# Moving the D·x skip term of the Mamba output from a TensorE diagonal matmul to a ScalarE write into the y PSUM bank

A Trainium2 kernel in raw Bass, reviewed for correctness before it was run.

## The reference

~~~python
import numpy as np
import jax
import jax.numpy as jnp
def _softmax(x, axis=-1):
    return jax.nn.softmax(x, axis=axis)
def _gelu(x):
    return jax.nn.gelu(x, approximate=True)
def _silu(x):
    return jax.nn.silu(x)
def _sigmoid(x):
    return jax.nn.sigmoid(x)
def _layernorm(x, axis=-1, eps=1e-05):
    m = jnp.mean(x, axis=axis, keepdims=True)
    v = jnp.var(x, axis=axis, keepdims=True)
    return (x - m) / jnp.sqrt(v + eps)
def _scatter_add(tgt, idx, src, axis=0):
    return tgt.at[idx].add(src)
def _segment_sum(src, seg, n):
    return jax.ops.segment_sum(src, seg, n)
kernel_name = 'mk_conv_seq_d2_conv_nchw192_r2_2932e1'
def setup_inputs(seed: int=0):
    np.random.seed(seed)
    _w = jnp.asarray
    def _rec_inputs():
        import jax
        import jax.numpy as jnp
        _gk = jax.random.key(seed)
        x = -0.0002221 + 1 * jax.random.normal(jax.random.fold_in(_gk, 1), (8, 96, 64, 64), jnp.float32)
        return x
    x = _rec_inputs()
    def _L0_conv_setup():
        import jax, jax.numpy as jnp
        import numpy as np
        B, C, H, W = (8, 96, 64, 64)
        E, HID, TOP_K = (4, 192, 2)
        key = jax.random.key(seed)
        ks = jax.random.split(key, 5)
        sn = lambda k, sh, sc: jax.random.normal(k, sh, jnp.float32) * sc
        return {'x': jax.random.normal(ks[0], (B, C, H, W), jnp.float32), 'router_w': sn(ks[1], (E, C), C ** (-0.5)), 'router_b': jnp.zeros((E,), jnp.float32), 'fc1_w': sn(ks[2], (E, HID, C), C ** (-0.5)), 'fc1_b': jnp.zeros((E, HID), jnp.float32), 'fc2_w': sn(ks[3], (E, C, HID), HID ** (-0.5)), 'fc2_b': jnp.zeros((E, C), jnp.float32), 'scale': jnp.array([0.1], jnp.float32)}
    _L0_conv_all = _L0_conv_setup()
    _L0_conv_in = {k: v for k, v in _L0_conv_all.items() if k in ('router_w', 'router_b', 'fc1_w', 'fc1_b', 'fc2_w', 'fc2_b', 'scale')}
    del _L0_conv_all
    def _L1_conv_setup():
        import jax, jax.numpy as jnp
        import numpy as np
        D_MODEL = 96
        D_STATE = 16
        D_CONV = 4
        EXPAND = 2
        D_INNER = EXPAND * D_MODEL
        DT_RANK = (D_MODEL + 15) // 16
        B_SZ, H_IMG, W_IMG = (4, 32, 32)
        LN_EPS = 1e-05
        def _mamba(x, W_in, conv_w, conv_b, W_xproj, W_dt, b_dt, A_log, D, W_out):
            Bb, L, _ = x.shape
            xz = x @ W_in
            xr, z = jnp.split(xz, 2, axis=-1)
            xc = jnp.transpose(xr, (0, 2, 1))
            xc = jax.lax.conv_general_dilated(xc, conv_w[:, None, :], (1,), [(D_CONV - 1, 0)], dimension_numbers=('NCH', 'OIH', 'NCH'), feature_group_count=D_INNER)
            xr = jax.nn.silu(jnp.transpose(xc + conv_b[None, :, None], (0, 2, 1)))
            dbl = xr @ W_xproj
            dt = jax.nn.softplus(dbl[..., :DT_RANK] @ W_dt + b_dt)
            Bm = dbl[..., DT_RANK:DT_RANK + D_STATE]
            Cm = dbl[..., DT_RANK + D_STATE:]
            A = -jnp.exp(A_log)
            def step(h, inp):
                dt_t, B_t, C_t, x_t = inp
                h = jnp.exp(dt_t[:, :, None] * A) * h + (dt_t * x_t)[:, :, None] * B_t[:, None, :]
                y_t = jnp.einsum('ben,bn->be', h, C_t)
                return (h, y_t)
            h0 = jnp.zeros((Bb, D_INNER, D_STATE), x.dtype)
            xs = (dt.transpose(1, 0, 2), Bm.transpose(1, 0, 2), Cm.transpose(1, 0, 2), xr.transpose(1, 0, 2))
            _, ys = jax.lax.scan(step, h0, xs)
            y = ys.transpose(1, 0, 2) + xr * D
            y = y * jax.nn.silu(z)
            return y @ W_out
        key = jax.random.key(seed)
        ks = jax.random.split(key, 8)
        s = lambda k, shape, sc: jax.random.normal(k, shape, jnp.float32) * sc
        dt_bias = float(np.log(np.expm1(0.01)))
        return {'x': jax.random.normal(ks[0], (B_SZ, D_MODEL, H_IMG, W_IMG), jnp.float32), 'gamma': jnp.ones((D_MODEL,), jnp.float32), 'beta': jnp.zeros((D_MODEL,), jnp.float32), 'W_in': s(ks[1], (D_MODEL, 2 * D_INNER), 0.05), 'conv_w': s(ks[2], (D_INNER, D_CONV), 0.3), 'conv_b': jnp.zeros((D_INNER,), jnp.float32), 'W_xproj': s(ks[3], (D_INNER, DT_RANK + 2 * D_STATE), 0.05), 'W_dt': s(ks[4], (DT_RANK, D_INNER), 0.1), 'b_dt': jnp.full((D_INNER,), dt_bias, jnp.float32), 'A_log': jnp.log(jnp.tile(jnp.arange(1, D_STATE + 1, dtype=jnp.float32), (D_INNER, 1))), 'D': jnp.ones((D_INNER,), jnp.float32), 'W_out': s(ks[5], (D_INNER, D_MODEL), 0.05)}
    _L1_conv_all = _L1_conv_setup()
    _L1_conv_in = {k: v for k, v in _L1_conv_all.items() if k in ('gamma', 'beta', 'W_in', 'conv_w', 'conv_b', 'W_xproj', 'W_dt', 'b_dt', 'A_log', 'D', 'W_out')}
    del _L1_conv_all
    return {'x': x, 'L0_conv_router_w': _L0_conv_in['router_w'], 'L0_conv_router_b': _L0_conv_in['router_b'], 'L0_conv_fc1_w': _L0_conv_in['fc1_w'], 'L0_conv_fc1_b': _L0_conv_in['fc1_b'], 'L0_conv_fc2_w': _L0_conv_in['fc2_w'], 'L0_conv_fc2_b': _L0_conv_in['fc2_b'], 'L0_conv_scale': _L0_conv_in['scale'], 'L1_conv_gamma': _L1_conv_in['gamma'], 'L1_conv_beta': _L1_conv_in['beta'], 'L1_conv_W_in': _L1_conv_in['W_in'], 'L1_conv_conv_w': _L1_conv_in['conv_w'], 'L1_conv_conv_b': _L1_conv_in['conv_b'], 'L1_conv_W_xproj': _L1_conv_in['W_xproj'], 'L1_conv_W_dt': _L1_conv_in['W_dt'], 'L1_conv_b_dt': _L1_conv_in['b_dt'], 'L1_conv_A_log': _L1_conv_in['A_log'], 'L1_conv_D': _L1_conv_in['D'], 'L1_conv_W_out': _L1_conv_in['W_out']}
def reference(x, L0_conv_router_w, L0_conv_router_b, L0_conv_fc1_w, L0_conv_fc1_b, L0_conv_fc2_w, L0_conv_fc2_b, L0_conv_scale, L1_conv_gamma, L1_conv_beta, L1_conv_W_in, L1_conv_conv_w, L1_conv_conv_b, L1_conv_W_xproj, L1_conv_W_dt, L1_conv_b_dt, L1_conv_A_log, L1_conv_D, L1_conv_W_out):
    import jax
    import jax.numpy as jnp
    def _L0_conv_ref(x, router_w, router_b, fc1_w, fc1_b, fc2_w, fc2_b, scale):
        import jax, jax.numpy as jnp
        import numpy as np
        B, C, H, W = (8, 96, 64, 64)
        E, HID, TOP_K = (4, 192, 2)
        b, c, h, w = x.shape
        e = router_w.shape[0]
        tokens = jnp.transpose(x, (0, 2, 3, 1)).reshape(b, h * w, c)
        logits = tokens @ router_w.T + router_b
        topv, topi = jax.lax.top_k(logits, TOP_K)
        wts = jax.nn.softmax(topv, axis=-1)
        gates = jnp.sum(jax.nn.one_hot(topi, e, dtype=tokens.dtype) * wts[..., None], axis=-2)
        out = jnp.zeros_like(tokens)
        for ei in range(e):
            hid = jax.nn.gelu(tokens @ fc1_w[ei].T + fc1_b[ei], approximate=False)
            y_e = hid @ fc2_w[ei].T + fc2_b[ei]
            out = out + gates[..., ei:ei + 1] * y_e
        out = jnp.transpose(out.reshape(b, h, w, c), (0, 3, 1, 2))
        return x + scale[0] * out
    def _L1_conv_ref(x, gamma, beta, W_in, conv_w, conv_b, W_xproj, W_dt, b_dt, A_log, D, W_out):
        import jax, jax.numpy as jnp
        import numpy as np
        D_MODEL = 96
        D_STATE = 16
        D_CONV = 4
        EXPAND = 2
        D_INNER = EXPAND * D_MODEL
        DT_RANK = (D_MODEL + 15) // 16
        B_SZ, H_IMG, W_IMG = (4, 32, 32)
        LN_EPS = 1e-05
        def _mamba(x, W_in, conv_w, conv_b, W_xproj, W_dt, b_dt, A_log, D, W_out):
            Bb, L, _ = x.shape
            xz = x @ W_in
            xr, z = jnp.split(xz, 2, axis=-1)
            xc = jnp.transpose(xr, (0, 2, 1))
            xc = jax.lax.conv_general_dilated(xc, conv_w[:, None, :], (1,), [(D_CONV - 1, 0)], dimension_numbers=('NCH', 'OIH', 'NCH'), feature_group_count=D_INNER)
            xr = jax.nn.silu(jnp.transpose(xc + conv_b[None, :, None], (0, 2, 1)))
            dbl = xr @ W_xproj
            dt = jax.nn.softplus(dbl[..., :DT_RANK] @ W_dt + b_dt)
            Bm = dbl[..., DT_RANK:DT_RANK + D_STATE]
            Cm = dbl[..., DT_RANK + D_STATE:]
            A = -jnp.exp(A_log)
            def step(h, inp):
                dt_t, B_t, C_t, x_t = inp
                h = jnp.exp(dt_t[:, :, None] * A) * h + (dt_t * x_t)[:, :, None] * B_t[:, None, :]
                y_t = jnp.einsum('ben,bn->be', h, C_t)
                return (h, y_t)
            h0 = jnp.zeros((Bb, D_INNER, D_STATE), x.dtype)
            xs = (dt.transpose(1, 0, 2), Bm.transpose(1, 0, 2), Cm.transpose(1, 0, 2), xr.transpose(1, 0, 2))
            _, ys = jax.lax.scan(step, h0, xs)
            y = ys.transpose(1, 0, 2) + xr * D
            y = y * jax.nn.silu(z)
            return y @ W_out
        Bb, C, Hh, Ww = x.shape
        x_flat = x.reshape(Bb, C, Hh * Ww).transpose(0, 2, 1)
        mu = x_flat.mean(-1, keepdims=True)
        var = ((x_flat - mu) ** 2).mean(-1, keepdims=True)
        x_norm = (x_flat - mu) * jax.lax.rsqrt(var + LN_EPS) * gamma + beta
        x_in = jnp.concatenate([x_norm, x_norm[:, ::-1]], axis=0)
        out2 = _mamba(x_in, W_in, conv_w, conv_b, W_xproj, W_dt, b_dt, A_log, D, W_out)
        out_fwd, out_rev = (out2[:Bb], out2[Bb:, ::-1])
        out = (out_fwd + out_rev) * 0.5 + x_flat
        return out.transpose(0, 2, 1).reshape(Bb, C, Hh, Ww)
    def _gn(v, G=32, eps=1e-05):
        B_, C_, H_, W_ = v.shape
        g = v.reshape(B_, G, C_ // G, H_, W_)
        m = jnp.mean(g, axis=(2, 3, 4), keepdims=True)
        s = jnp.var(g, axis=(2, 3, 4), keepdims=True)
        return ((g - m) / jnp.sqrt(s + eps)).reshape(v.shape)
    def _ln_c(v, eps=1e-06):
        m = jnp.mean(v, axis=1, keepdims=True)
        s = jnp.var(v, axis=1, keepdims=True)
        return (v - m) / jnp.sqrt(s + eps)
    def _ln_t(v, eps=1e-05):
        m = jnp.mean(v, axis=-1, keepdims=True)
        s = jnp.var(v, axis=-1, keepdims=True)
        return (v - m) / jnp.sqrt(s + eps)
    def _to_tokens(v):
        B_, C_, H_, W_ = v.shape
        return v.reshape(B_, C_, H_ * W_).transpose(0, 2, 1)
    def _from_tokens(t, like):
        B_, C_, H_, W_ = like.shape
        return t.transpose(0, 2, 1).reshape(B_, C_, H_, W_)
    x = _L0_conv_ref(x, L0_conv_router_w, L0_conv_router_b, L0_conv_fc1_w, L0_conv_fc1_b, L0_conv_fc2_w, L0_conv_fc2_b, L0_conv_scale)
    x = _L1_conv_ref(x, L1_conv_gamma, L1_conv_beta, L1_conv_W_in, L1_conv_conv_w, L1_conv_conv_b, L1_conv_W_xproj, L1_conv_W_dt, L1_conv_b_dt, L1_conv_A_log, L1_conv_D, L1_conv_W_out)
    return x
_drawn_inputs = setup_inputs
def setup_inputs(seed=0):
    import zlib
    import numpy as np
    out = dict(_drawn_inputs(seed))
    spreads = {'L0_conv_router_b': (0.0, 0.8),
     'L0_conv_fc1_b': (0.0, 0.8),
     'L0_conv_fc2_b': (0.0, 0.8),
     'L1_conv_gamma': (1.0, 0.6),
     'L1_conv_beta': (0.0, 0.8),
     'L1_conv_conv_b': (0.0, 0.783),
     'L1_conv_b_dt': (-4.600165843963623, 0.6),
     'L1_conv_D': (1.0, 0.6)}
    factors = {'L1_conv_W_xproj': 8.0, 'L1_conv_W_dt': 8.0, 'L1_conv_A_log': 8.0}
    for name, (base, spread) in spreads.items():
        noise = np.random.default_rng([zlib.crc32(name.encode()), seed]).standard_normal(out[name].shape)
        drawn = base * np.exp(spread * noise) if base else spread * noise
        out[name] = jnp.asarray(drawn.astype(out[name].dtype))
    for name, factor in factors.items():
        out[name] = (out[name] * factor).astype(out[name].dtype)
    return out
~~~

## The kernel before

This version passed the check below.

Parts that the change does not touch are left out, as marked.

~~~python
import concourse.bass as bass
from concourse import mybir
from contextlib import ExitStack
import numpy as np
IMGS, C, PIX = 8, 96, 4096
E, HID = 4, 192
DI, NST, RANK, TAPS = 192, 16, 6, 4
P = 128
CH = 512
NCH = PIX // CH
NT = DI * NST // P
HT = E * HID // P
GRP = 32
DR = DI - P
BLK = IMGS * PIX // P
WIN = CH + 2 * (TAPS - 1)
PADW = PIX + 2 * (TAPS - 1)
BODIES = 2 * NCH
LN_EPS = 1e-5
BATCH = 4
NB = NT // BATCH
QUADS = NST // 4
GROUPS = DI // GRP
LOW = 2
HIGH = NB - LOW
SLOTS = 5
RING = 3
LEAD = 2
BC = 2 * NST
# ... lines 30 to 35 left out
HIGH_SLOTS = ((0, 1, 2, 0), (1, 2, 0, 1))
# ... lines 37 to 64 left out
WB = 3
D_BANKS = [("D1", 1), ("D0", 2)]
# ... lines 67 to 81 left out
PRO_PIECE = ([("GT", 2)] + [(f"H{m}", m % 3) for m in range(HT)] + [(f"G{m}", 1 - m % 2) for m in range(HT)]
             + [("Y2", 2), ("MU", 2), ("VAR", 2)])
PRO_U = [("U0", 1), ("U1", 2)]
PRO_D = list(D_BANKS)
PRO_LAST = [("GT", 2)] + [(f"H{m}", m % 3) for m in range(HT)] + [(f"G{m}", 1 + m % 2) for m in range(HT)]
PRO = [count(PRO_PIECE, i) * (NCH - 1) + count(PRO_LAST, i) + 2 * count(PRO_U, i) + count(PRO_D, i) for i in range(WB)]
# ... lines 88 to 106 left out
PER_IMAGE = [sum(fills(run, i) for run in kinds()) for i in range(WB)]
# ... lines 108 to 138 left out
def moe_mamba(nc, A):
    f32, bf16 = mybir.dt.float32, mybir.dt.bfloat16
    ALU, ACT, AX = mybir.AluOpType, mybir.ActivationFunctionType, mybir.AxisListType
    ctx = ExitStack()
    with ctx:
        def sb(name, shape, dt=f32):
            return ctx.enter_context(nc.sbuf_tensor(name, shape, dt))
        def sem(name):
            return ctx.enter_context(nc.semaphore(name))
        def dram(name, shape):
            return nc.dram_tensor(name, shape, f32, kind="Internal").ap()
# ... lines 150 to 162 left out
        wr = sb("wr", [C, E])
        rb = sb("rb", [P, E])
        w_in = sb("w_in", [C, DI + 2 * P])
        w_g = sb("w_g", [C + 1, DI + 2 * P])
        gam = sb("gam", [C, 1])
        bet = sb("bet", [C, 1])
        w_u = sb("w_u", [C + 1, TAPS, DI])
        cb = [sb("cb0", [P, 1]), sb("cb1", [DR, 1])]
        wx = [sb("wx0", [P, RANK + BC]), sb("wx1", [DR, RANK + BC])]
        wxT = sb("wxT", [RANK, DI])
        wdt = sb("wdt", [RANK, DI])
        w_d = [sb("wd0", [P, DI + BC]), sb("wd1", [DR + 1, DI + BC])]
        araw = sb("araw", [P, NT])
        amat = sb("amat", [P, NT])
        mask = sb("mask", [P, 4])
        dvec = [sb("dv0", [P, 1]), sb("dv1", [DR, 1])]
        diag = [sb("dg0", [P, P]), sb("dg1", [DR, P])]
        wo0 = sb("wo0", [P, C])
        wo1 = sb("wo1", [P, C])
        red = sb("red", [P, GRP])
        gsel = sb("gsel", [3 * E, HT, P], bf16)
        ident = sb("ident", [P, P])
        identb = sb("identb", [P, P], bf16)
        mean = sb("mean", [C, C])
        centre = sb("centre", [C, C])
        konst = sb("konst", [P, 1])
        EPS = konst[:, 0:1]
        g3 = sb("g3", [P, BLK, 3 * E], bf16)
        gT = sb("gT", [3 * E, CH], bf16)
        xp = sb("xp", [C, CH])
        hid = sb("hid", [P, HT, CH])
        x2p = sb("x2p", [C, CH])
        xc = sb("xc", [C, CH])
        sq = sb("sq", [C, CH])
        xnp = sb("xnp", [C, CH])
        win = sb("win", [C + 1, 2, WIN])
        xr = [sb("xr0", [P, 2, CH]), sb("xr1", [DR + 1, 2, CH])]
        S = sb("S", [P, 3, CH])
        bc = sb("bc", [P, CH])
        lo = sb("lo", [P, 2 * LOW, CH])
        hi = sb("hi", [P, 2, 2 * HIGH, CH])
        bR = sb("bR", [P, 2, QUADS, CH])
        cR = sb("cR", [P, 2, QUADS, CH])
        X = sb("X", [P, SLOTS, BATCH, CH])
        carry = sb("carry", [P, NT])
        yf = sb("yf", [P, 2, CH])
        yb = sb("yb", [P, 2, CH])
        yr0 = sb("yr0", [P, CH])
        yr1 = sb("yr1", [P, 2, CH])
        sz0 = sb("sz0", [P, 2, CH])
        sz1 = sb("sz1", [P, 2, CH])
        xf = sb("xf", [C, CH])
        ps = [ctx.enter_context(nc.psum_tensor(f"ps{i}", [P, CH], f32)) for i in range(8)]
        p_a, p_b, p_y, p_w = ps[0:RING], ps[3], ps[4], ps[5:8]
        s_ld = sem("weights_loaded")
        s_cst = sem("setup_vector")
# ... lines 219 to 234 left out
        s_sbc = sem("bc_stored")
        s_lo = sem("low_replicated")
        s_hi = sem("high_replicated")
        s_b = sem("b_replicated")
        s_c = sem("c_replicated")
        s_pb = sem("b_in_psum")
        s_exp = sem("dA_ready")
        s_bl = sem("dBx_low_ready")
        s_bh = sem("dBx_high_ready")
        s_scan = sem("h_ready")
        s_seen = sem("batch_scanned")
        s_carry = sem("carry_ready")
        s_hc = sem("hC_ready")
        s_sum = sem("y_summed")
        s_ev = sem("y_evacuated")
        s_ys = [sem("forward_y_high_stored"), sem("forward_y_low_stored")]
        s_yl = [sem("forward_y_high_loaded"), sem("forward_y_low_loaded")]
        s_gelu = sem("gelu_done")
        s_win = [sem("window0_loaded"), sem("window1_loaded")]
        s_met = sem("waits_met")
        s_xp = sem("piece_loaded")
        s_sqr = sem("ln_square")
        s_rs = sem("ln_rstd")
        s_xn = sem("ln_done")
        s_x2s = sem("x2_stored")
        s_xns = sem("xn_stored")
        s_xf = sem("residual_loaded")
        s_out = sem("out_stored")
        s_tail = sem("last_chunk")
        block = ctx.enter_context(nc.Block())
        def body_number(img, q, rev, odd):
# ... lines 266 to 268 left out
        def piece_before(img, j):
            return (img, NCH - 1) if isinstance(j, int) and j == 0 else (next_image(img), j - 1)
        def finished(img, q, rev, odd):
            if rev:
                return img, chunk_of(q, rev, odd) + 1, img * NCH + q * 2 + odd - 1
            return img - 1, 0, img * NCH - 1
        def next_image(img):
            return (img + 1) % IMGS
        @block.sync
        def _(sp):
            def wait_alone(semaphore, value):
                sp.wait_ge(semaphore, value)
                sp.sem_inc(s_met, 1)
            loads = [
                (w1[:, :], A["w1T"]), (w2[:, :, :], A["w2T"]), (b1[:, :], A["b1"]), (b2f[:, :], A["b2"]),
                (wr[:, :], A["wrT"]), (w_in[:, :], A["w_in"]), (gam[:, :], A["gamma"]), (bet[:, :], A["beta"]),
                (cb[0][:, :], A["conv_b"][0:P, :]), (cb[1][:, :], A["conv_b"][P:DI, :]),
                (wx[0][:, :], A["w_x"][0:P, :]), (wx[1][:, :], A["w_x"][P:DI, :]), (wxT[:, :], A["w_xT"]),
                (wdt[:, :], A["w_dt"]), (w_d[1][DR:DR + 1, 0:DI], A["b_dt"].rearrange("c o -> o c")),
                (araw[:, :], A["a_log"]), (dvec[0][:, :], A["d"][0:P, :]), (dvec[1][:, :], A["d"][P:DI, :]),
                (wo0[:, :], A["w_out"][0:P, :]), (wo1[:, :], A["w_out_low"]),
                (red[:, :], A["c_red"]), (ident[:, :], A["c_ident"]), (mean[:, :], A["c_mean"]), (mask[:, :], A["c_mask"]),
                (X[:, 0, 0, :], A["c_perm"]),
                (hid[0:3 * E, 1, :], A["c_gate"][:, 0:CH]), (hid[0:3 * E, 2, 0:HT * P - CH], A["c_gate"][:, CH:HT * P]),
                (scl[:, :], A["scale"].partition_broadcast(P)), (rb[:, :], A["router_b"].partition_broadcast(P)),
                (hi[0:C + 1, 0, 0:2, :].rearrange("p a t -> p (a t)")[:, 0:TAPS * DI], A["conv_w"].partition_broadcast(C + 1)),
            ]
            for credit in (s_x2s, s_xns, s_out, s_sbc, *s_ys):
                sp.sem_inc(credit, 16)
            for credit in (s_slo, s_shi):
                sp.sem_inc(credit, 32)
            for out, src in loads:
                sp.dma_start(out, src).then_inc(s_ld, 16)
            assert len(loads) == N_LOADS
            with sp.Fori(0, IMGS) as i:
# ... lines 304 to 318 left out
            def load_window(image, chunk, par, pieces):
                if pieces is not None:
                    wait_alone(s_xns, pieces * 16 + 16)
                sp.dma_start(win[:, par, :], xn_d[bass.ds(image, 1), :, bass.ds(chunk * CH, WIN)].rearrange("o c t -> (o c) t")).then_inc(s_win[par], 16)
            def store_low(b, par):
                wait_alone(s_dtx[1], b + 1)
                sp.dma_start(lo_d[par, 0:DR, :], S[0:DR, 2, :]).then_inc(s_slo, 16)
                sp.dma_start(lo_d[par, DR:P, :], bc[0:DR, :]).then_inc(s_slo, 16)
            def store_bc(b, par):
                wait_alone(s_bc, b + 1)
                sp.dma_start(bc_d[par, :, :], bc[DR:DR + BC, :]).then_inc(s_sbc, 16)
            def store_high(b, par):
                wait_alone(s_dtx[0], b + 1)
# ... lines 332 to 382 left out
            def load_residual(img, chunk, f):
                wait_alone(s_x2s, (img + 1) * (NCH * 16) + 16)
                wait_alone(s_out, f * 16 + 16)
                sp.dma_start(xf[:, :], x2_d[bass.ds(img, 1), :, bass.ds(chunk * CH, CH)].rearrange("o c t -> (o c) t")).then_inc(s_xf, 16)
            def store_y(low, n, chunk):
                wait_alone(s_ev, n * 2 + (3 if low else 4))
                sp.dma_start(y_d[bass.ds(chunk, 1), low, :, :].rearrange("o p t -> (o p) t"), yf[:, low, :]).then_inc(s_ys[low], 16)
            def load_y(low, stored, chunk, after):
                wait_alone(s_ys[low], stored * 16 + 16)
                wait_alone(s_sum, after)
                sp.dma_start(yb[:, low, :], y_d[bass.ds(chunk, 1), low, :, :].rearrange("o p t -> (o p) t")).then_inc(s_yl[low], 16)
            def body(img, q, rev, odd, head, last, before, p0, u, even, ahead):
                fin = before == 1
                n, pc = body_number(img, q, rev, odd), piece_number(img, q, rev)
# ... lines 397 to 454 left out
        def _(pe):
            mm = nc.tensor.matmul
            pe.wait_ge(s_ld, 16 * N_LOADS)
            mm(ps[0][0:1, 0:DI + 2 * P], bet[:, :], w_in[:, :], start=True, stop=True).then_inc(s_setup_pe, 1)
            mm(ps[1][:, 0:DI], wxT[:, 0:P], wdt[:, :], start=True, stop=True).then_inc(s_setup_pe, 1)
            mm(ps[2][0:DR, 0:DI], wxT[:, P:DI], wdt[:, :], start=True, stop=True).then_inc(s_setup_pe, 1)
            for q in range(QUADS):
                last = mm(ps[3][:, NT * q:NT * q + NT], X[:, 0, 0, P * q:P * q + P], araw[:, :], start=True, stop=True)
# ... lines 463 to 465 left out
            with pe.Fori(0, IMGS) as i:
                for half in range(2):
                    pe.wait_ge(s_xl[half], i * 64 + 64)
                    pe.wait_ge(s_rc, i * 2 + half + 1)
                    for b in range(16):
                        last = mm(ps[6 + half][:, E * b:E * b + E], bR[0:C, half, b // 4, P * (b % 4):P * (b % 4) + P],
                                  wr[:, :], start=True, stop=True)
                    last.then_inc(s_rt, 1)
            def begin(u, name):
                bank, at = u.at[name]
                pe.wait_ge(s_pf[bank], at + 1)
                return p_w[bank]
            def ready(u, name, last):
                last.then_inc(s_pr[u.at[name][0]], 1)
            def gates_transposed(image, j, u):
# ... lines 481 to 486 left out
            def hidden(m, pc, u):
                if m == 0:
                    pe.wait_ge(s_xp, pc * 16 + 16)
                ready(u, f"H{m}", mm(begin(u, f"H{m}")[:, :], w1[:, P * m:P * m + P], xp[:, :], start=True, stop=True))
            def gate_rows(m, u, gt):
                if m == 0:
                    bank, at = gt.at["GT"]
                    pe.wait_ge(s_pf[bank], at + 2)
                ready(u, f"G{m}", mm(begin(u, f"G{m}")[:, :], gsel[:, m, :], gT[:, :], start=True, stop=True))
            def residual(u):
                mm(begin(u, "Y2")[0:C, :], ident[0:C, 0:C], xp[:, :], start=True, stop=False)
            def expert_out(m, u, gu):
                if gu is not None:
                    bank, at = gu.at[f"G{m}"]
                    pe.wait_ge(s_pf[bank], at + 2)
                mm(p_w[u.at["Y2"][0]][0:C, :], w2[:, m, :], hid[:, m, :], start=False, stop=False)
            def expert_bias(u):
                for s in range(3):
                    last = mm(p_w[u.at["Y2"][0]][0:C, :], b2s[:, s, :], gT[:, :], start=False, stop=(s == 2))
                ready(u, "Y2", last)
            def ln_mean(u):
                ready(u, "MU", mm(begin(u, "MU")[0:C, :], centre[:, :], x2p[:, :], start=True, stop=True))
            def ln_var(pc, u):
                pe.wait_ge(s_sqr, pc + 1)
                ready(u, "VAR", mm(begin(u, "VAR")[0:C, :], mean[:, :], sq[:, :], start=True, stop=True))
            def project(half, par, rev, u):
                out, a, m = begin(u, f"U{half}"), P * half, (P, DR)[half]
                for t in range(TAPS):
                    at = 2 * (TAPS - 1) - t if rev else t
                    last = mm(out[0:m, :], w_u[:, t, a:a + m], win[:, par, at:at + CH], start=(t == 0), stop=(t == TAPS - 1))
                ready(u, f"U{half}", last)
            def project_z(half, par, u):
                a = DI + P * half
                ready(u, f"Z{half}", mm(begin(u, f"Z{half}")[:, :], w_g[:, a:a + P], win[:, par, TAPS - 1:TAPS - 1 + CH],
                                        start=True, stop=True))
            def project_dt(par, x, u):
                for name in ("U0", "U1"):
                    bank, at = x.at[name]
                    pe.wait_ge(s_pf[bank], at + 2)
                outs = begin(u, "D1"), begin(u, "D0")
                for out, name, a, m in ((outs[0], "D1", P, DR + BC), (outs[1], "D0", 0, P)):
                    mm(out[0:m, :], w_d[0][:, a:a + m], xr[0][:, par, :], start=True, stop=False)
                    ready(u, name, mm(out[0:m, :], w_d[1][:, a:a + m], xr[1][:, par, :], start=False, stop=True))
            def y_begin(low, n, f, par):
                pe.wait_ge(s_ev, n * 2 + (2 if low else 3))
                mm(p_y[:, :], diag[low][:, :], xr[low][0:(P, DR)[low], par, :], start=True, stop=False, skip_group_check=True)
                if f is not None:
                    pe.wait_ge(s_yl[low], f * 16 + 16)
                    mm(p_y[:, :], ident[:, :], yb[:, low, :], start=False, stop=False, skip_group_check=True)
            def sum_states(n, s, par):
                pe.wait_ge(s_hc, n * NB + (s + 2))
                for j in range(BATCH):
                    last = mm(p_y[GRP * j:GRP * j + GRP, :], red[:, :], X[:, slot(par, s), j, :], start=False,
                              stop=(s in (LOW - 1, NB - 1)), skip_group_check=True)
                last.then_inc(s_sum, 1)
            def finish(u, n, f, par):
                pe.wait_ge(s_ev, n * 2 + 4)
                pe.wait_ge(s_xf, f * 16 + 16)
                out = begin(u, "OUT") if u is not None else p_b
                mm(out[0:C, :], ident[0:C, 0:C], xf[:, :], start=True, stop=False)
                mm(out[0:C, :], wo0[:, :], yr0[:, :], start=False, stop=False)
                last = mm(out[0:C, :], wo1[:, :], yr1[:, par, :], start=False, stop=True)
                if u is not None:
                    ready(u, "OUT", last)
                else:
                    last.then_inc(s_tail, 1)
            def first_layer(j, u):
# ... lines 554 to 556 left out
                for m in range(2):
                    gate_rows(m, u, u)
            pe.wait_ge(s_ready, 1)
            with pe.Fori(0, NCH - 1) as j:
                u = piece_uses(j)
                first_layer(j, u)
                residual(u)
                for m in range(HT):
                    expert_out(m, u, u)
                    if m + 2 < HT:
                        gate_rows(m + 2, u, u)
                expert_bias(u)
                ln_mean(u)
                ln_var(j, u)
            last_piece, first, second, rest, following = prologue_uses()
            first_layer(NCH - 1, last_piece)
            for m in range(2, HT):
                gate_rows(m, last_piece, last_piece)
            for m in (HT - 2, HT - 1):
                bank, at = last_piece.at[f"G{m}"]
                pe.wait_ge(s_pf[bank], at + 2)
            for par, u in ((0, first), (1, second)):
                pe.wait_ge(s_win[par], 16)
                for half in range(2):
                    project(half, par, 0, u)
            project_dt(0, first, rest)
            project_dt(1, second, following)
            def body(img, q, rev, odd, head, last, before, p0, u, even, ahead):
                fin = before == 1
                n, pc = body_number(img, q, rev, odd), piece_number(img, q, rev)
                par, nxt, j = odd, 1 - odd, q + (NCH // 2) * rev
                nrev = (rev == 1) != (last and odd == 1)
                urev = (rev == 1) != last
                nimg = next_image(img)
                f = img * NCH + q * 2 + odd if rev else None
                windows = (img * (BODIES // 2) + q + ((NCH // 2) * rev + 2)) * 16
                if odd:
# ... lines 594 to 596 left out
                else:
                    residual(u)
                    for m in range(3):
                        expert_out(m, u, None)
                    if before is not None:
                        sum_states(n - 1, NB - 2, nxt)
                    expert_out(3, u, None)
                    expert_out(4, u, None)
                    if before is not None:
                        sum_states(n - 1, NB - 1, nxt)
                    expert_out(5, u, None)
                    expert_bias(u)
                y_begin(1, n, f, par)
# ... lines 610 to 625 left out
                gate_rows(rows + 1, u, even)
                pe.wait_ge(s_win[par], windows)
                project(0, par, urev, u)
                gate_rows(rows + 2, u, even)
# ... lines 630 to 643 left out
        def _(act):
            A_ = nc.scalar.activation
            for credit in (*s_pf, s_bh):
                act.sem_inc(credit, 1)
            act.sem_inc(s_ev, 2)
            act.wait_ge(s_setup_pe, 3)
            A_(w_g[C:C + 1, :], ps[0][0:1, 0:DI + 2 * P], ACT.Copy).then_inc(s_setup_act, 1)
            A_(w_d[0][:, 0:DI], ps[1][:, 0:DI], ACT.Copy).then_inc(s_setup_act, 1)
            A_(w_d[1][0:DR, 0:DI], ps[2][0:DR, 0:DI], ACT.Copy).then_inc(s_setup_act, 1)
            act.wait_ge(s_gm, 1)
            A_(amat[:, :], amat[:, :], ACT.Exp).then_inc(s_setup_act, 1)
            eg = X[:, 0, 0:2, :]
            act.wait_ge(s_gm, 2)
            A_(eg, eg, ACT.Exp).then_inc(s_ge, 1)
            act.wait_ge(s_ready, 1)
            def begin(u, name):
                bank, at = u.at[name]
                act.wait_ge(s_pr[bank], at + 1)
                return p_w[bank]
            def free(u, name, ins):
# ... lines 664 to 672 left out
            def copy_x2(u, pc):
                out = begin(u, "Y2")
                act.wait_ge(s_x2s, pc * 16 + 16)
                free(u, "Y2", A_(x2p[:, :], out[0:C, :], ACT.Copy))
            def ln_centred(u, pc):
                out = begin(u, "MU")
                act.wait_ge(s_xn, pc + 1)
                A_(sq[:, :], out[0:C, :], ACT.Square).then_inc(s_sqr, 1)
                free(u, "MU", A_(xc[:, :], out[0:C, :], ACT.Copy))
            def copy_out(u):
                free(u, "OUT", A_(xf[:, :], begin(u, "OUT")[0:C, :], ACT.Copy))
            def ln_rstd(u, pc):
                out = begin(u, "VAR")
                free(u, "VAR", A_(sq[:, :], out[0:C, :], ACT.Ln, bias=EPS[0:C, :]))
                bank, at = u.at["VAR"]
                act.wait_ge(s_pf[bank], at + 2)
                A_(sq[:, :], sq[:, :], ACT.Exp, scale=-0.5).then_inc(s_rs, 1)
            def silu_x(u, par):
                begin(u, "U1")
                for k, m in enumerate((P, DR)):
                    free(u, f"U{k}", A_(xr[k][0:m, par, :], begin(u, f"U{k}")[0:m, :], ACT.Silu, bias=cb[k][:, :]))
            def silu_z(u, zpar):
                for k, sz in ((1, sz1), (0, sz0)):
                    free(u, f"Z{k}", A_(sz[:, zpar, :], begin(u, f"Z{k}")[:, :], ACT.Silu))
            LOG = (S[:, 0, :], S[0:DR, 2, :])
            ROWS_OF = (P, DR)
            def softplus_start(k, u, b):
                act.wait_ge((s_shi, s_slo)[k], b * 32 + 32)
                A_(LOG[k], begin(u, f"D{k}")[0:ROWS_OF[k], :], ACT.Abs).then_inc(s_sp[k], 1)
                act.wait_ge(s_sp[k], b * 3 + 1)
                A_(LOG[k], LOG[k], ACT.Exp, scale=-1.0).then_inc(s_sp[k], 1)
            def softplus_log(k, b):
                act.wait_ge(s_sp[k], b * 3 + 2)
                A_(LOG[k], LOG[k], ACT.Ln, bias=1.0).then_inc(s_sp[k], 1)
            def copy_bc(u, b):
                act.wait_ge(s_sbc, b * 16 + 16)
                A_(bc[DR:DR + BC, :], p_w[u.at["D1"][0]][DR:DR + BC, :], ACT.Copy).then_inc(s_bc, 1)
            def copy_b(n, h, par):
                if h == 0:
                    act.wait_ge(s_b, n * 64 + 64)
                act.wait_ge(s_bh, n * HIGH + (h + 1))
                A_(p_b[:, :], bR[:, par, h, :], ACT.Copy).then_inc(s_pb, 1)
            def exp_dA(n, i, par):
                if i == 0:
                    act.wait_ge(s_lo, n * 64 + 64)
                if i == LOW * BATCH:
                    act.wait_ge(s_hi, n * 64 + 64)
                act.wait_ge(s_scan, n * NT + (i - RING + 1 + 8))
                _, group = tile(i)
                dt = lo[:, group - HIGH, :] if i < LOW * BATCH else hi[:, par, group, :]
                A_(p_a[i % RING][:, :], dt, ACT.Exp, scale=amat[:, column(i):column(i) + 1]).then_inc(s_exp, 1)
            def evacuate(n, low, f):
                act.wait_ge(s_ys[low], f * 16 + 16)
                act.wait_ge(s_sum, n * NB + (NB + (LOW if low else NB)))
                A_(yf[:, low, :], p_y[:, :], ACT.Copy).then_inc(s_ev, 1)
            with act.Fori(0, NCH - 1) as j:
                u = piece_uses(j)
                copy_gates(u)
                gelu(u, range(HT))
                copy_x2(u, j)
                ln_centred(u, j)
                ln_rstd(u, j)
            last_piece, first, second, rest, _ = prologue_uses()
            copy_gates(last_piece)
            gelu(last_piece, range(HT))
            silu_x(first, 0)
            silu_x(second, 1)
            main_tables()
            for k in (1, 0):
                softplus_start(k, rest, 0)
                if k == 1:
                    copy_bc(rest, 0)
                softplus_log(k, 0)
            for i in range(LEAD):
                exp_dA(0, i, 0)
            def body(img, q, rev, odd, head, last, before, p0, u, even, ahead):
                n, pc = body_number(img, q, rev, odd), piece_number(img, q, rev)
                par, nxt = odd, 1 - odd
                nrev = (rev == 1) != (last and odd == 1)
                for i in range(NT):
                    if i + LEAD < NT:
                        exp_dA(n, i + LEAD, par)
                    else:
                        exp_dA(n + 1, i + LEAD - NT, nxt)
                    if i == 0:
                        softplus_start(1, u, n + 1)
                    if i == 1:
                        copy_bc(u, n + 1)
                        softplus_log(1, n + 1)
                    if i == 2:
                        softplus_start(0, u, n + 1)
                    if i == 3:
                        softplus_log(0, n + 1)
                    if i == 5 and before == 0:
                        evacuate(n - 1, 0, img * NCH + (NCH - 1 if rev else q * 2 + odd - 1))
                    if i == 5:
                        copy_b(n, 0, par)
                    if i == 6 and not odd:
                        copy_x2(u, pc - 1)
                    if i == 7 and not odd:
                        ln_centred(u, pc - 1)
                    if i == 8:
                        if before == 1:
                            copy_out(u)
                        copy_b(n, 1, par)
                    if i == 9 and not odd:
                        copy_gates(u)
                    if i == 10 and not odd:
                        ln_rstd(u, pc - 1)
                    if i == 11:
                        gelu(u, range(3, 6) if odd else range(3))
                    if i == 12:
                        copy_b(n, 2, par)
                    if i == 13 and not rev:
                        evacuate(n, 1, img * NCH + q * 2 + odd)
                    if i == 16:
                        copy_b(n, 3, par)
                    if i == 19:
                        silu_x(u, par)
                        if nrev:
                            silu_z(u, nxt)
                        main_tables()
            bodies(act, body)
            act.wait_ge(s_tail, 1)
            A_(xf[:, :], p_b[0:C, :], ACT.Copy).then_inc(s_tail, 1)
        @block.vector
        def _(dve):
            V = nc.vector
            dve.sem_inc(s_scan, 8)
            dve.sem_inc(s_rc, 2)
            step = [0]
# ... lines 804 to 807 left out
            dve.wait_ge(s_ld, 16 * N_LOADS)
            link(V.memset(konst[:, 0:1], LN_EPS))
            link(V.tensor_tensor(centre[:, :], ident[0:C, 0:C], mean[:, :], ALU.subtract))
            link(V.tensor_copy(gsel[:, 0:4, :], hid[0:3 * E, 1, :].rearrange("p (r c) -> p r c", r=4)))
            link(V.tensor_copy(gsel[:, 4:6, :], hid[0:3 * E, 2, 0:2 * P].rearrange("p (r c) -> p r c", r=2)))
            link(V.tensor_copy(identb[:, :], ident[:, :]))
            link(V.tensor_scalar(w2[:, :, :], w2[:, :, :], scl[:, :], None, ALU.mult))
            link(V.tensor_scalar(b2f[:, :], b2f[:, :], scl[0:3 * E, :], None, ALU.mult))
            link(V.tensor_copy(b2s[:, 0, :], b2f[:, :]))
            link(V.tensor_tensor(b2r[:, :], b2f[:, :], b2s[:, 0, :], ALU.subtract))
            link(V.tensor_copy(b2s[:, 1, :], b2r[:, :]))
            link(V.tensor_tensor(b2s[:, 2, :], b2r[:, :], b2s[:, 1, :], ALU.subtract))
            link(V.tensor_scalar(w_g[0:C, :], w_in[:, :], gam[:, :], None, ALU.mult))
            link(V.tensor_scalar(wo0[:, :], wo0[:, :], 0.5, None, ALU.mult))
            link(V.tensor_scalar(wo1[:, :], wo1[:, :], 0.5, None, ALU.mult))
            link(V.memset(diag[1][:, :], 0.0))
            link(V.memset(w_d[1][DR:DR + 1, DI:DI + BC], 0.0))
            link(V.memset(xr[1][DR:DR + 1, :, :], 1.0))
            for k in range(2):
                m = (P, DR)[k]
                link(V.tensor_scalar(diag[k][:, 0:m], ident[0:m, 0:m], dvec[k][:, :], None, ALU.mult))
                for half in range(2):
                    link(V.tensor_copy(w_d[k][0:m, DI + NST * half:DI + NST * half + NST].rearrange("p (k q) -> p k q", k=4),
                                       wx[k][:, RANK + NST * half:RANK + NST * half + NST].rearrange("p (q k) -> p k q", k=4)))
            dve.wait_ge(s_setup_pe, 4)
            spread = X[:, 1, 0, 0:QUADS * NT].rearrange("p (i c) -> p i c", c=4)
            link(V.tensor_tensor(spread, ps[3][:, 0:QUADS * NT].rearrange("p (i c) -> p i c", c=4),
                                 mask[:, :].unsqueeze(1).to_broadcast([P, NT, 4]), ALU.mult))
            V.reduce_sum(amat[:, :], spread, AX.X).then_inc(s_gm, 1)
            dve.wait_ge(s_setup_act, 4)
            link(V.tensor_scalar(amat[:, :], amat[:, :], -1.0, None, ALU.mult))
            cw = hi[0:C + 1, 0, 0:2, :].rearrange("p a t -> p (a t)")[:, 0:TAPS * DI].rearrange("p (k c) -> p k c", k=TAPS)
            for k in range(TAPS):
                link(V.tensor_tensor(w_u[:, k, :], w_g[:, 0:DI], cw[:, k, :], ALU.mult))
            link(V.memset(hi[0:C + 1, 1, 0, 0:TAPS - 1], 0.0))
            link(V.memset(hi[0:1, 1, 2:4, :], 1.0))
# ... lines 844 to 857 left out
            for j in range(E):
# ... lines 859 to 862 left out
                if j < E - 1:
                    k = E - 1 - j
                    link(V.tensor_tensor(cmp_[:, :, j + 1:E], lj.to_broadcast([P, BLK, k]), lg[:, :, j + 1:E], ALU.is_ge))
                    link(V.tensor_tensor(rank[:, :, j + 1:E], rank[:, :, j + 1:E], cmp_[:, :, j + 1:E], ALU.add))
            link(V.tensor_scalar(rank, rank, 1.5, None, ALU.is_lt))
            link(V.reduce_max(mx, lg, AX.X))
            V.tensor_tensor(eg, lg, mx.unsqueeze(2).to_broadcast([P, BLK, E]), ALU.subtract).then_inc(s_gm, 1)
# ... lines 870 to 889 left out
            LOG = (S[:, 0, :], S[0:DR, 2, :])
            ROWS_OF = (P, DR)
# ... lines 892 to 895 left out
            def times_b(n, h, par):
# ... lines 897 to 902 left out
                V.tensor_tensor(X[:, slot(par, s), :, :], hi[:, par, HIGH:2 * HIGH, :],
                                p_b[:, :].unsqueeze(1).to_broadcast([P, BATCH, CH]), ALU.mult).then_inc(s_bh, 1)
            def scan(n, i, rev, par, head):
                s, j = divmod(i, BATCH)
# ... lines 907 to 915 left out
                if rev:
                    a, h = a[:, ::-1], h[:, ::-1]
                V.tensor_tensor_scan(h, a, h, 0.0 if head else carry[:, i:i + 1], ALU.mult, ALU.add).then_inc(s_scan, 1)
            def gate_y(n, low, zpar):
                dve.wait_ge(s_sum, n * NB + (NB + (LOW if low else NB)))
                V.tensor_tensor(yr1[:, zpar, :] if low else yr0[:, :], p_y[:, :], (sz1 if low else sz0)[:, zpar, :], ALU.mult).then_inc(s_ev, 1)
            with dve.Fori(0, NCH - 1) as j:
                u = piece_uses(j)
# ... lines 924 to 928 left out
            for k in (1, 0):
                make_dt(k, rest, 0)
            def body(img, q, rev, odd, head, last, before, p0, u, even, ahead):
                fin = before == 1
                n, pc = body_number(img, q, rev, odd), piece_number(img, q, rev)
# ... lines 934 to 951 left out
        def _(pool):
            G = nc.gpsimd
# ... lines 954 to 956 left out
            def normalise(pc):
                pool.wait_ge(s_rs, pc + 1)
                pool.wait_ge(s_xns, pc * 16 + 16)
                G.tensor_tensor(xnp[:, :], xc[:, :], sq[:, :], ALU.mult).then_inc(s_xn, 1)
            DT, DTX, ROWS_OF = (S[:, 0, :], S[0:DR, 2, :]), (S[:, 1, :], bc[0:DR, :]), (P, DR)
            def times_x(k, u, par):
                bank, at = u.at[f"D{k}"]
                pool.wait_ge(s_pf[bank], at + 2)
                G.tensor_tensor(DTX[k], DT[k], xr[k][0:ROWS_OF[k], par, :], ALU.mult).then_inc(s_dtx[k], 1)
            def quads(t, par, s):
                if s < LOW:
# ... lines 968 to 972 left out
            def times_b(n, s, par):
# ... lines 974 to 978 left out
                G.tensor_tensor(batch(par, s), lo[:, LOW:2 * LOW, :].unsqueeze(1).to_broadcast([P, 2, 2, CH]),
                                quads(bR, par, s), ALU.mult).then_inc(s_bl, 1)
            def times_c(n, s, par, rev):
                if s == 0:
# ... lines 983 to 986 left out
                pool.wait_ge(s_carry, n * NB + (s + 2))
                G.tensor_tensor(batch(par, s), batch(par, s), quads(cR, par, s), ALU.mult).then_inc(s_hc, 1)
            with pool.Fori(0, NCH - 1) as j:
                normalise(j)
# ... lines 991 to 993 left out
            for s in range(LOW):
                times_b(0, s, 0)
            def body(img, q, rev, odd, head, last, before, p0, u, even, ahead):
                n, pc = body_number(img, q, rev, odd), piece_number(img, q, rev)
                par, nxt = odd, 1 - odd
# ... lines 999 to 1011 left out
N_LOADS = 30
# ... lines 1013 to 1015 left out
def kernel(**inputs):
# ... lines 1017 to 1020 left out
    laid = {
# ... lines 1022 to 1025 left out
        "b2": np.tile(a[L0 + "fc2_b"], (3, 1)),
# ... lines 1027 to 1046 left out
    for name, v in laid.items():
        v = np.ascontiguousarray(v)
        arrays[f"in_{name}"] = v
        A[name] = nc.dram_tensor(f"in_{name}", v.shape, mybir.dt.from_np(v.dtype), kind="ExternalInput").ap()
    A["out"] = nc.dram_tensor("out", [IMGS, C, PIX], mybir.dt.float32, kind="ExternalOutput").ap()
# ... lines 1052 to 1055 left out
~~~

## The change

Each half-body used to start its y accumulation with a full-size fp32 matmul by a diagonal matrix of D. This version relieves TensorE: ScalarE writes D·x straight into the y bank with a per-partition scale, and the state-sum matmuls add onto it. One opening matmul in the prologue marks the whole bank as written, and no later matmul there uses `start=True`. New semaphores `s_open` and `s_seed` order the opening, the seeds and the accumulation; `xr[1]` and `dvec[1]` grow to 128 partitions so that the low half can be seeded across the whole bank.

~~~diff
--- before.py
+++ after.py
@@ -174,10 +174,9 @@
         w_d = [sb("wd0", [P, DI + BC]), sb("wd1", [DR + 1, DI + BC])]
         araw = sb("araw", [P, NT])
         amat = sb("amat", [P, NT])
         mask = sb("mask", [P, 4])
-        dvec = [sb("dv0", [P, 1]), sb("dv1", [DR, 1])]
-        diag = [sb("dg0", [P, P]), sb("dg1", [DR, P])]
+        dvec = [sb("dv0", [P, 1]), sb("dv1", [P, 1])]
         wo0 = sb("wo0", [P, C])
         wo1 = sb("wo1", [P, C])
         red = sb("red", [P, GRP])
         gsel = sb("gsel", [3 * E, HT, P], bf16)
@@ -195,9 +194,9 @@
         xc = sb("xc", [C, CH])
         sq = sb("sq", [C, CH])
         xnp = sb("xnp", [C, CH])
         win = sb("win", [C + 1, 2, WIN])
-        xr = [sb("xr0", [P, 2, CH]), sb("xr1", [DR + 1, 2, CH])]
+        xr = [sb("xr0", [P, 2, CH]), sb("xr1", [P, 2, CH])]
         S = sb("S", [P, 3, CH])
         bc = sb("bc", [P, CH])
         lo = sb("lo", [P, 2 * LOW, CH])
         hi = sb("hi", [P, 2, 2 * HIGH, CH])
@@ -246,8 +245,10 @@
         s_carry = sem("carry_ready")
         s_hc = sem("hC_ready")
         s_sum = sem("y_summed")
         s_ev = sem("y_evacuated")
+        s_open = sem("y_bank_opened")
+        s_seed = sem("y_seeded")
         s_ys = [sem("forward_y_high_stored"), sem("forward_y_low_stored")]
         s_yl = [sem("forward_y_high_loaded"), sem("forward_y_low_loaded")]
         s_gelu = sem("gelu_done")
         s_win = [sem("window0_loaded"), sem("window1_loaded")]
@@ -284,9 +285,9 @@
                 (wr[:, :], A["wrT"]), (w_in[:, :], A["w_in"]), (gam[:, :], A["gamma"]), (bet[:, :], A["beta"]),
                 (cb[0][:, :], A["conv_b"][0:P, :]), (cb[1][:, :], A["conv_b"][P:DI, :]),
                 (wx[0][:, :], A["w_x"][0:P, :]), (wx[1][:, :], A["w_x"][P:DI, :]), (wxT[:, :], A["w_xT"]),
                 (wdt[:, :], A["w_dt"]), (w_d[1][DR:DR + 1, 0:DI], A["b_dt"].rearrange("c o -> o c")),
-                (araw[:, :], A["a_log"]), (dvec[0][:, :], A["d"][0:P, :]), (dvec[1][:, :], A["d"][P:DI, :]),
+                (araw[:, :], A["a_log"]), (dvec[0][:, :], A["d"][0:P, :]), (dvec[1][0:DR, :], A["d"][P:DI, :]),
                 (wo0[:, :], A["w_out"][0:P, :]), (wo1[:, :], A["w_out_low"]),
                 (red[:, :], A["c_red"]), (ident[:, :], A["c_ident"]), (mean[:, :], A["c_mean"]), (mask[:, :], A["c_mask"]),
                 (X[:, 0, 0, :], A["c_perm"]),
                 (hid[0:3 * E, 1, :], A["c_gate"][:, 0:CH]), (hid[0:3 * E, 2, 0:HT * P - CH], A["c_gate"][:, CH:HT * P]),
@@ -525,12 +526,11 @@
                     pe.wait_ge(s_pf[bank], at + 2)
                 outs = begin(u, "D1"), begin(u, "D0")
                 for out, name, a, m in ((outs[0], "D1", P, DR + BC), (outs[1], "D0", 0, P)):
                     mm(out[0:m, :], w_d[0][:, a:a + m], xr[0][:, par, :], start=True, stop=False)
-                    ready(u, name, mm(out[0:m, :], w_d[1][:, a:a + m], xr[1][:, par, :], start=False, stop=True))
+                    ready(u, name, mm(out[0:m, :], w_d[1][:, a:a + m], xr[1][0:DR + 1, par, :], start=False, stop=True))
             def y_begin(low, n, f, par):
-                pe.wait_ge(s_ev, n * 2 + (2 if low else 3))
-                mm(p_y[:, :], diag[low][:, :], xr[low][0:(P, DR)[low], par, :], start=True, stop=False, skip_group_check=True)
+                pe.wait_ge(s_seed, n * 2 + (1 if low else 2))
                 if f is not None:
                     pe.wait_ge(s_yl[low], f * 16 + 16)
                     mm(p_y[:, :], ident[:, :], yb[:, low, :], start=False, stop=False, skip_group_check=True)
             def sum_states(n, s, par):
@@ -568,8 +568,9 @@
                 expert_bias(u)
                 ln_mean(u)
                 ln_var(j, u)
             last_piece, first, second, rest, following = prologue_uses()
+            mm(p_y[:, :], ident[:, :], xr[1][:, 0, :], start=True, stop=True).then_inc(s_open, 1)
             first_layer(NCH - 1, last_piece)
             for m in range(2, HT):
                 gate_rows(m, last_piece, last_piece)
             for m in (HT - 2, HT - 1):
@@ -720,8 +721,11 @@
                 act.wait_ge(s_scan, n * NT + (i - RING + 1 + 8))
                 _, group = tile(i)
                 dt = lo[:, group - HIGH, :] if i < LOW * BATCH else hi[:, par, group, :]
                 A_(p_a[i % RING][:, :], dt, ACT.Exp, scale=amat[:, column(i):column(i) + 1]).then_inc(s_exp, 1)
+            def seed(n, low, par):
+                act.wait_ge(s_ev, n * 2 + (2 if low else 3))
+                A_(p_y[:, :], xr[low][:, par, :], ACT.Copy, scale=dvec[low][:, :]).then_inc(s_seed, 1)
             def evacuate(n, low, f):
                 act.wait_ge(s_ys[low], f * 16 + 16)
                 act.wait_ge(s_sum, n * NB + (NB + (LOW if low else NB)))
                 A_(yf[:, low, :], p_y[:, :], ACT.Copy).then_inc(s_ev, 1)
@@ -737,8 +741,9 @@
             gelu(last_piece, range(HT))
             silu_x(first, 0)
             silu_x(second, 1)
             main_tables()
+            act.wait_ge(s_open, 1)
             for k in (1, 0):
                 softplus_start(k, rest, 0)
                 if k == 1:
                     copy_bc(rest, 0)
@@ -762,12 +767,15 @@
                     if i == 2:
                         softplus_start(0, u, n + 1)
                     if i == 3:
                         softplus_log(0, n + 1)
-                    if i == 5 and before == 0:
-                        evacuate(n - 1, 0, img * NCH + (NCH - 1 if rev else q * 2 + odd - 1))
                     if i == 5:
                         copy_b(n, 0, par)
+                        if before == 0:
+                            evacuate(n - 1, 0, img * NCH + (NCH - 1 if rev else q * 2 + odd - 1))
+                            seed(n, 1, par)
+                    if i == 6 and before != 0:
+                        seed(n, 1, par)
                     if i == 6 and not odd:
                         copy_x2(u, pc - 1)
                     if i == 7 and not odd:
                         ln_centred(u, pc - 1)
@@ -784,8 +792,11 @@
                     if i == 12:
                         copy_b(n, 2, par)
                     if i == 13 and not rev:
                         evacuate(n, 1, img * NCH + q * 2 + odd)
+                        seed(n, 0, par)
+                    if i == 14 and rev:
+                        seed(n, 0, par)
                     if i == 16:
                         copy_b(n, 3, par)
                     if i == 19:
                         silu_x(u, par)
@@ -819,14 +830,14 @@
             link(V.tensor_tensor(b2s[:, 2, :], b2r[:, :], b2s[:, 1, :], ALU.subtract))
             link(V.tensor_scalar(w_g[0:C, :], w_in[:, :], gam[:, :], None, ALU.mult))
             link(V.tensor_scalar(wo0[:, :], wo0[:, :], 0.5, None, ALU.mult))
             link(V.tensor_scalar(wo1[:, :], wo1[:, :], 0.5, None, ALU.mult))
-            link(V.memset(diag[1][:, :], 0.0))
+            link(V.memset(dvec[1][DR:P, :], 0.0))
             link(V.memset(w_d[1][DR:DR + 1, DI:DI + BC], 0.0))
+            link(V.memset(xr[1][DR:P, :, :], 0.0))
             link(V.memset(xr[1][DR:DR + 1, :, :], 1.0))
             for k in range(2):
                 m = (P, DR)[k]
-                link(V.tensor_scalar(diag[k][:, 0:m], ident[0:m, 0:m], dvec[k][:, :], None, ALU.mult))
                 for half in range(2):
                     link(V.tensor_copy(w_d[k][0:m, DI + NST * half:DI + NST * half + NST].rearrange("p (k q) -> p k q", k=4),
                                        wx[k][:, RANK + NST * half:RANK + NST * half + NST].rearrange("p (q k) -> p k q", k=4)))
             dve.wait_ge(s_setup_pe, 4)
~~~

## The check

The check is the build for the chip, then a run in the instruction-level simulator with its race detector on. The run must end, and the outputs must be finite and agree with the reference within bounds. The ways it can end:

A. it passes
B. a data race: two accesses to the same memory (SBUF, PSUM or DRAM) that nothing orders, a PSUM bank conflict among them
C. a semaphore race: a wait that different increments can meet, or an increment or clear that is not ordered with a wait and can change what the wait sees
D. deadlock or hang: instructions wait on each other for ever, whether the build finds the cycle, the simulator stops, or the run times out
E. NaN or inf turns up in an output or on the way
F. wrong values: finite, but they differ from the reference by more than the check allows
G. a read of memory that was never written or still holds another tile's data, or an access out of bounds
H. the build refuses the kernel: no space, an operand or instruction that the hardware rules do not allow, or a check of the builder such as low-precision accumulation
I. the chip stops the program with an error

## The review, before the run

**Written-bits of `p_y`.** The state sums now all use `start=False`, so they add only where the bit is set. The Trainium skill's PSUM page says that ScalarE writes neither set nor clear these bits. It also says that a non-zero seed survives only where an earlier matmul left the bit set. The opener `mm(p_y[:, :], ident[:, :], xr[1][:, 0, :], start=True, stop=True)` covers 128 partitions × 512 columns. No shown `start=True` reaches `ps[4]` afterwards, and `stop` has no effect on the bits. The scheme is sound.

**Order around `p_y`.** `s_ev` starts at 2 and gains 2 per body.
- `seed(n,1)` waits for 2n+2, which means both reads of body n-1 are done.
- `seed(n,0)` waits for 2n+3, which means the low read of body n is done.
- `s_seed` starts at 0 and PE waits for 2n+1 and 2n+2.
- Each body seeds exactly twice. The low seed is at i=5 if `before == 0`, otherwise at i=6. The high seed is at i=13 if forward, otherwise at i=14.
- The opener is ordered before the first seed by `act.wait_ge(s_open, 1)`.

No bank conflict or ambiguous wait found.

**`xr` reuse.** Seeds read `xr[low][:, par, :]` on ACT. Its writer is `silu_x`, also on ACT. Read-after-write is closed through `s_pf`, PE `project_dt`, `s_pr` and `softplus_start`. Write-after-read is closed through `s_seed`, PE and U1, provided `y_begin(0)` still precedes `project(1)`, as the old kernel needed.

**Deadlock.** At i=6 with `before == 1`, ACT waits for DVE's `gate_y(n-1,0)`. ACT has then issued dA up to tile 8. The old `copy_out` at i=8 already needed that gate before `copy_b(n,1)`, so only a gate placed after scan 9 or 10 would hang. At i=14 in reverse, dA is issued up to tile 16, and the low sum needs only tiles 0 to 7. Moving `copy_b(n,0)` ahead of `evacuate` is harmless: `bR` for body n was already needed by Pool's low batches. The exact DVE positions are not shown, so a small risk remains.

**Low-half padding.** `dvec[1][DR:P]` is 0, `xr[1][DR:P]` is 0 and row 64 is then set to 1.0, so rows 64–127 are seeded with 0, as the old zeroed `diag[1]` columns gave. `project_dt` now slices `xr[1][0:DR + 1, par, :]`, keeping K=65. Start partition 64 is legal.

**Scale operand.** Copy with a [P,1] scale is `scale * in`, and the fp32 write into PSUM is legal.

**Least trusted: the moving operand of the opener.** It reads all 128 partitions of `xr[1][:, 0, :]`. By then set-up has written only `V.memset(xr[1][DR:P, :, :], 0.0)` and `V.memset(xr[1][DR:DR + 1, :, :], 1.0)`, which is rows 64–127.

Rows 0–63 are first written by `silu_x(first, 0)`. That waits for U1 from `project(...)`, which PE issues after the opener. No shown load targets `xr[1]`, and its former 65-partition shape makes scratch use in the omitted set-up unlikely. So 64 × 512 fp32 values are read before any write.

The simulator holds NaN there. NaN times the identity's zeros is NaN, so every element of `p_y` becomes NaN. The seed later overwrites all of it, so the outputs would recover if only they were inspected. A simulator that checks operands or results on the way stops at this matmul. An operand that is certainly initialised, or a memset of all of `xr[1]`, would remove the problem.

Chances: A 18, B 4, C 2, D 5, E 22, F 4, G 42, H 2, I 1.

Forecast: G

## The result

The version read memory that it had not written, or went out of bounds.

~~~text
RuntimeError: Attempt to read data for sbuf tensor xr1 (id: 52) accessed memory that's partially uninitialized
~~~

## The repair

A later version passed the same check. Against the failing version:

~~~diff
--- before.py
+++ after.py
@@ -563,19 +563,21 @@
                 residual(u)
                 for m in range(HT):
                     expert_out(m, u, u)
                     if m + 2 < HT:
                         gate_rows(m + 2, u, u)
                 expert_bias(u)
                 ln_mean(u)
                 ln_var(j, u)
             last_piece, first, second, rest, following = prologue_uses()
-            mm(p_y[:, :], ident[:, :], xr[1][:, 0, :], start=True, stop=True).then_inc(s_open, 1)
+            for k in range(CH // P):
+                last = mm(p_y[:, P * k:P * k + P], ident[:, :], ident[:, :], start=(k == 0), stop=(k == CH // P - 1), skip_group_check=True)
+            last.then_inc(s_open, 1)
             first_layer(NCH - 1, last_piece)
             for m in range(2, HT):
                 gate_rows(m, last_piece, last_piece)
             for m in (HT - 2, HT - 1):
                 bank, at = last_piece.at[f"G{m}"]
                 pe.wait_ge(s_pf[bank], at + 2)
             for par, u in ((0, first), (1, second)):
                 pe.wait_ge(s_win[par], 16)
                 for half in range(2):
~~~

## Why

**The fault.** The change adds this matmul to the prologue:

`mm(p_y[:, :], ident[:, :], xr[1][:, 0, :], start=True, stop=True).then_inc(s_open, 1)`

Its moving operand is all 128 partitions of `xr1` in slot 0. When it runs, only half of them have been written.

- Set-up writes `xr[1][DR:P, :, :]` with 0.0 and then row `DR` with 1.0. With `DR = DI - P` = 64, that covers rows 64 to 127.
- Rows 0 to 63 come from `silu_x`, which writes `xr[k][0:m, par, :]` with m = `DR` for k = 1. Its first call is `silu_x(first, 0)`.
- That call starts with `begin(u, "U1")`, which waits on ACT for the projection into `U1`. PE issues that projection in the `project(half, par, 0, u)` loop, after the opener, after `first_layer(NCH - 1, last_piece)` and after the gate rows.

So rows 0 to 63 cannot be written before the opener. It reads 64 × 512 values that nothing has written beside 64 × 512 that have been, which fits "partially uninitialized" for `xr1`. The run ended at this read.

The message names the tensor, not the instruction. The other readers of `xr1` that are shown do not fit. `project_dt` takes rows 0 to 64 and first waits for `U0` and `U1` to be freed. `times_x` on Pool takes rows 0 to 63 and first waits for `D1` to be freed. `seed` takes all 128 rows, but on ACT in the body, after both prologue calls of `silu_x`.

In the version before, `xr1` had 65 rows, and the diagonal matmul read only 64 of them, in the body. The early full-height read came with the change.

**The repair.** The operand becomes `ident[:, :]`. It is loaded by DMA, and PE has waited for it with `pe.wait_ge(s_ld, 16 * N_LOADS)`. `ident` is 128 columns wide, so `for k in range(CH // P)` issues four matmuls that cover 4 × 128 = 512 columns, the whole bank on all 128 partitions.

`start=(k == 0)` belongs to the cure. A `start=True` matmul clears the written-bits of the whole bank in the 32-partition quadrants it writes, here all four. If all four had it, only the last 128 columns would keep their bits set, and the first sum into each quadrant would overwrite the first seed in the other 384, setting their bits again (not run). With it on the first only, the other three find their bits clear, overwrite, and set them.

`last.then_inc(s_open, 1)` gives the same single increment, after the last of the four. `skip_group_check=True` matches the other accumulating matmuls into `p_y` and does not touch the uninitialised read. Whether the builder would object without it is not shown.

This removes the read itself and does not merely hide it. The values left in the bank are irrelevant either way: PE waits for `s_seed` before it adds anything, and `seed` first overwrites the full `p_y[:, :]`. The opener is needed for its bits, not its data.

**What the runs settle.** The repair changes only the opener, and that version passed. Outside the opener, the change therefore held no fault the check sees: seeds, semaphore counts, the reordered evacuation and the padding of `dvec[1]` all stand. A memset of rows 0 to 63 of `xr[1]` in set-up should also cure it (not run).

## On a chip

Probably only the checker objects. By the code, the opener's products are fully overwritten by `seed` before anything reads or adds to them, and by the Trainium skill's PSUM page any matmul write sets the bits and a ScalarE write leaves them alone. That stale SBUF contents as an operand have no other effect on a chip is not shown.

## The review in hindsight

The review named the faulty line and forecast the right letter. The deciding step was to list, for the opener's operand, which rows had a writer by then: "set-up has written only" rows 64–127, while "Rows 0–63 are first written by `silu_x(first, 0)`", which waits for U1, "which PE issues after the opener". That is the whole fault, and it was readable from the two memsets and the order of the PE prologue.

It also saw that the values did not matter, since "The seed later overwrites all of it", and so placed the failure at the read and not in the output. Its 22 on NaN fits a simulator that inspects results and not operands. The run stopped at the operand read, before any product. The points it called safe outside the opener are borne out, as far as the check sees, by the repaired version, which left them alone and passed.

Its first suggested remedy, "An operand that is certainly initialised", is the one the repair took.

## What to carry to other kernels

When a matmul is issued only for its side effect on PSUM's written-bits, its operands still count as reads: check that every row and column is written by then, even if the result is thrown away. When a tile grows to more partitions, list the writer of each row range and set it against the first full-height read in program order. If such an opener is split over several matmuls in one bank, only the first in each 32-partition quadrant may clear the bits, because the clear covers the whole bank in every quadrant the matmul writes.
